# Reordering of the first token group across the tensor, scalar, GpSimd and vector streams, with warm-up matmuls added at the start

A Trainium2 kernel in raw Bass, reviewed for correctness before it was run.

## The reference

~~~python
import numpy as np
import jax
import jax.numpy as jnp
def _softmax(x, axis=-1):
    return jax.nn.softmax(x, axis=axis)
def _gelu(x):
    return jax.nn.gelu(x, approximate=True)
def _silu(x):
    return jax.nn.silu(x)
def _sigmoid(x):
    return jax.nn.sigmoid(x)
def _layernorm(x, axis=-1, eps=1e-05):
    m = jnp.mean(x, axis=axis, keepdims=True)
    v = jnp.var(x, axis=axis, keepdims=True)
    return (x - m) / jnp.sqrt(v + eps)
def _scatter_add(tgt, idx, src, axis=0):
    return tgt.at[idx].add(src)
def _segment_sum(src, seg, n):
    return jax.ops.segment_sum(src, seg, n)
kernel_name = 'mk_cond_seq_d1_seqx_r4_be7537'
def setup_inputs(seed: int=0):
    np.random.seed(seed)
    _w = jnp.asarray
    def _rec_inputs():
        import jax
        import jax.numpy as jnp
        _rk = jax.random.key(seed)
        x = -0.0002928 + 1 * jax.random.normal(jax.random.fold_in(_rk, 1), (32, 64, 256), jnp.float32)
        _lenS = 64 - jax.random.randint(jax.random.fold_in(_rk, 7), (32,), 0, max(1, 64 // 4) + 1, jnp.int32)
        _lenS2 = 64 - jax.random.randint(jax.random.fold_in(_rk, 8), (32,), 0, max(1, 64 // 4) + 1, jnp.int32)
        cond_1024 = 0.000887014 + 1.03683 * jax.random.normal(jax.random.fold_in(_rk, 11), (32, 256), jnp.float32)
        _validS = jnp.arange(64)[None, :] < _lenS[:, None]
        _validS2 = jnp.arange(64)[None, :] < _lenS2[:, None]
        _causal = jnp.tril(jnp.ones((64, 64), dtype=bool))
        mask_BxS_ik0 = jnp.where(jnp.broadcast_to(_validS[:, :], (32, 64)), 0, 1).astype(jnp.int32)
        return (x, cond_1024, mask_BxS_ik0)
    x, cond_1024, mask_BxS_ik0 = _rec_inputs()
    def _L0_cond_setup():
        import jax, jax.numpy as jnp
        import numpy as np
        EMBED = 256
        HEADS = 16
        HEAD_DIM = EMBED // HEADS
        MLP = 4 * EMBED
        EPS = 1e-06
        def _adaln(x, c, norm_w, scale_w, scale_b, shift_w, shift_b):
            sc = jax.nn.silu(c)
            shift = sc @ shift_w.T + shift_b
            scale = jnp.clip(sc @ scale_w.T + scale_b + 1.0, 0.1, 10.0)
            norm = jnp.maximum(jnp.linalg.norm(x, axis=-1, keepdims=True) * x.shape[-1] ** (-0.5), EPS)
            h = x / norm * norm_w
            return h * scale[:, None, :] + shift[:, None, :]
        def _attention(x, attention_mask, qkv_w, proj_w, proj_b):
            B, N, C = x.shape
            qkv = (x @ qkv_w.T).reshape(B, N, 3, HEADS, HEAD_DIM)
            q = qkv[:, :, 0].transpose(0, 2, 1, 3)
            k = qkv[:, :, 1].transpose(0, 2, 1, 3)
            v = qkv[:, :, 2].transpose(0, 2, 1, 3)
            attn = jnp.einsum('bhnd,bhmd->bhnm', q, k) * HEAD_DIM ** (-0.5)
            mask = attention_mask[:, None, None, :]
            attn = jnp.where(mask == 0, -jnp.inf, attn)
            all_inf = jnp.all(attn == -jnp.inf, axis=-1, keepdims=True)
            attn = jnp.where(all_inf, 0.0, attn)
            p = jax.nn.softmax(attn, axis=-1)
            out = jnp.einsum('bhnm,bhmd->bhnd', p, v).transpose(0, 2, 1, 3).reshape(B, N, C)
            return out @ proj_w.T + proj_b
        def _mlp(x, w1, b1, w2, b2):
            h = x @ w1.T + b1
            x1, x2 = jnp.split(h, 2, axis=-1)
            return jax.nn.silu(x1) * x2 @ w2.T + b2
        key = jax.random.key(seed)
        ks = jax.random.split(key, 16)
        B, N, C = (2, 512, EMBED)
        x = jax.random.normal(ks[0], (B, N, C), dtype=jnp.float32)
        c = jax.random.normal(ks[1], (B, C), dtype=jnp.float32)
        attention_mask = jax.random.randint(ks[2], (B, N), 0, 2, dtype=jnp.int32)
        s = 0.02
        params = {'norm_w': jnp.ones((C,), jnp.float32), 'scale_w': s * jax.random.normal(ks[3], (C, C), jnp.float32), 'scale_b': s * jax.random.normal(ks[4], (C,), jnp.float32), 'shift_w': s * jax.random.normal(ks[5], (C, C), jnp.float32), 'shift_b': s * jax.random.normal(ks[6], (C,), jnp.float32), 'qkv_w': s * jax.random.normal(ks[7], (3 * C, C), jnp.float32), 'proj_w': s * jax.random.normal(ks[8], (C, C), jnp.float32), 'proj_b': s * jax.random.normal(ks[9], (C,), jnp.float32), 'mlp_w1': s * jax.random.normal(ks[10], (2 * MLP, C), jnp.float32), 'mlp_b1': s * jax.random.normal(ks[11], (2 * MLP,), jnp.float32), 'mlp_w2': s * jax.random.normal(ks[12], (C, MLP), jnp.float32), 'mlp_b2': s * jax.random.normal(ks[13], (C,), jnp.float32)}
        return {'x': x, 'c': c, 'attention_mask': attention_mask, **params}
    _L0_cond_all = _L0_cond_setup()
    _L0_cond_in = {k: v for k, v in _L0_cond_all.items() if k in ('norm_w', 'scale_w', 'scale_b', 'shift_w', 'shift_b', 'qkv_w', 'proj_w', 'proj_b', 'mlp_w1', 'mlp_b1', 'mlp_w2', 'mlp_b2')}
    del _L0_cond_all
    return {'x': x, 'cond_1024': cond_1024, 'mask_BxS_ik0': mask_BxS_ik0, 'L0_cond_norm_w': _L0_cond_in['norm_w'], 'L0_cond_scale_w': _L0_cond_in['scale_w'], 'L0_cond_scale_b': _L0_cond_in['scale_b'], 'L0_cond_shift_w': _L0_cond_in['shift_w'], 'L0_cond_shift_b': _L0_cond_in['shift_b'], 'L0_cond_qkv_w': _L0_cond_in['qkv_w'], 'L0_cond_proj_w': _L0_cond_in['proj_w'], 'L0_cond_proj_b': _L0_cond_in['proj_b'], 'L0_cond_mlp_w1': _L0_cond_in['mlp_w1'], 'L0_cond_mlp_b1': _L0_cond_in['mlp_b1'], 'L0_cond_mlp_w2': _L0_cond_in['mlp_w2'], 'L0_cond_mlp_b2': _L0_cond_in['mlp_b2']}
def reference(x, cond_1024, mask_BxS_ik0, L0_cond_norm_w, L0_cond_scale_w, L0_cond_scale_b, L0_cond_shift_w, L0_cond_shift_b, L0_cond_qkv_w, L0_cond_proj_w, L0_cond_proj_b, L0_cond_mlp_w1, L0_cond_mlp_b1, L0_cond_mlp_w2, L0_cond_mlp_b2):
    import jax
    import jax.numpy as jnp
    def _L0_cond_ref(x, c, attention_mask, norm_w, scale_w, scale_b, shift_w, shift_b, qkv_w, proj_w, proj_b, mlp_w1, mlp_b1, mlp_w2, mlp_b2):
        import jax, jax.numpy as jnp
        import numpy as np
        EMBED = 256
        HEADS = 16
        HEAD_DIM = EMBED // HEADS
        MLP = 4 * EMBED
        EPS = 1e-06
        def _adaln(x, c, norm_w, scale_w, scale_b, shift_w, shift_b):
            sc = jax.nn.silu(c)
            shift = sc @ shift_w.T + shift_b
            scale = jnp.clip(sc @ scale_w.T + scale_b + 1.0, 0.1, 10.0)
            norm = jnp.maximum(jnp.linalg.norm(x, axis=-1, keepdims=True) * x.shape[-1] ** (-0.5), EPS)
            h = x / norm * norm_w
            return h * scale[:, None, :] + shift[:, None, :]
        def _attention(x, attention_mask, qkv_w, proj_w, proj_b):
            B, N, C = x.shape
            qkv = (x @ qkv_w.T).reshape(B, N, 3, HEADS, HEAD_DIM)
            q = qkv[:, :, 0].transpose(0, 2, 1, 3)
            k = qkv[:, :, 1].transpose(0, 2, 1, 3)
            v = qkv[:, :, 2].transpose(0, 2, 1, 3)
            attn = jnp.einsum('bhnd,bhmd->bhnm', q, k) * HEAD_DIM ** (-0.5)
            mask = attention_mask[:, None, None, :]
            attn = jnp.where(mask == 0, -jnp.inf, attn)
            all_inf = jnp.all(attn == -jnp.inf, axis=-1, keepdims=True)
            attn = jnp.where(all_inf, 0.0, attn)
            p = jax.nn.softmax(attn, axis=-1)
            out = jnp.einsum('bhnm,bhmd->bhnd', p, v).transpose(0, 2, 1, 3).reshape(B, N, C)
            return out @ proj_w.T + proj_b
        def _mlp(x, w1, b1, w2, b2):
            h = x @ w1.T + b1
            x1, x2 = jnp.split(h, 2, axis=-1)
            return jax.nn.silu(x1) * x2 @ w2.T + b2
        x = x + _attention(_adaln(x, c, norm_w, scale_w, scale_b, shift_w, shift_b), attention_mask, qkv_w, proj_w, proj_b)
        x = x + _mlp(_adaln(x, c, norm_w, scale_w, scale_b, shift_w, shift_b), mlp_w1, mlp_b1, mlp_w2, mlp_b2)
        return x
    x = _L0_cond_ref(x, cond_1024, mask_BxS_ik0, L0_cond_norm_w, L0_cond_scale_w, L0_cond_scale_b, L0_cond_shift_w, L0_cond_shift_b, L0_cond_qkv_w, L0_cond_proj_w, L0_cond_proj_b, L0_cond_mlp_w1, L0_cond_mlp_b1, L0_cond_mlp_w2, L0_cond_mlp_b2)
    return x
_drawn_inputs = setup_inputs
def setup_inputs(seed=0):
    import zlib
    import numpy as np
    out = dict(_drawn_inputs(seed))
    spreads = {'L0_cond_norm_w': (1.0, 0.6)}
    factors = {'L0_cond_scale_w': 3.961,
     'L0_cond_scale_b': 22.36,
     'L0_cond_shift_b': 8.0,
     'L0_cond_proj_b': 2.744,
     'L0_cond_mlp_b1': 8.0,
     'L0_cond_mlp_b2': 2.7}
    for name, (base, spread) in spreads.items():
        noise = np.random.default_rng([zlib.crc32(name.encode()), seed]).standard_normal(out[name].shape)
        drawn = base * np.exp(spread * noise) if base else spread * noise
        out[name] = jnp.asarray(drawn.astype(out[name].dtype))
    for name, factor in factors.items():
        out[name] = (out[name] * factor).astype(out[name].dtype)
    return out
~~~

## The kernel before

This version passed the check below.

Parts that the change does not touch are left out, as marked.

~~~python
from contextlib import ExitStack
import concourse.bass as bass
from concourse import mybir
F32 = mybir.dt.float32
F32R = mybir.dt.float32r
BF16 = mybir.dt.bfloat16
F16 = mybir.dt.float16
I32 = mybir.dt.int32
ALU = mybir.AluOpType
ACT = mybir.ActivationFunctionType
AX_X = mybir.AxisListType.X
P = 128
BATCH, SEQ, C = 32, 64, 256
HEADS = 16
D = C // HEADS
F = 4 * C
TILES = 4
GTOK = TILES * P
GROUPS = BATCH * SEQ // GTOK
BT = P // SEQ
BG = TILES * BT
NT = GROUPS * TILES
CK = C // P
HC = HEADS // CK
FJ = F // P
PAIRS = HEADS // 2
SCALE = float(D) ** -0.5
EPS = 1e-6
MASKED = -1.0e30
EXP_SHIFT = 9.7
VW = D + 1
WCH = 1024
QK_AT, V_AT = 0, CK * 2 * C
PR_AT = V_AT + CK * C
W1_AT = PR_AT + CK * C
W2_AT = W1_AT + CK * 2 * F
W_COLS = W2_AT + FJ * C
W_CHUNKS = W_COLS // WCH
W_LO_DVE = (0, 3, 4)
SCALE_B, SHIFT_B, NORM_W, MLP_B1 = 0, CK, 2 * CK, 3 * CK
VEC_COLS = 3 * CK + 2 * FJ
def block_kernel(nc, x, cond_t, mask, weights, mod_w, vecs, rows, out):
    x_v = x.rearrange("(g t p) c -> g p t c", g=GROUPS, t=TILES)
    out_v = out.rearrange("(n p) c -> n p c", p=P)
    with ExitStack() as ctx:
        def sb(name, shape, dt=F32):
            return ctx.enter_context(nc.sbuf_tensor(name, shape, dt))
        def ps(name, shape):
            return ctx.enter_context(nc.psum_tensor(name, shape, F32))
        def sem(name):
            return ctx.enter_context(nc.semaphore(name))
        w_hi = sb("w_hi", [P, W_COLS], F32R)
        w_lo = sb("w_lo", [P, W_COLS], F32R)
        w_raw = sb("w_raw", [P, 2, WCH])
        vec = sb("vec", [P, VEC_COLS])
        proj_b = sb("proj_b", [P, C])
        mlp_b2 = sb("mlp_b2", [P, C])
        ident = sb("ident", [P, P])
        head_rows = sb("head_rows", [P, HC])
        exp_shift = sb("exp_shift", [P, 1])
        neg_half = sb("neg_half", [P, TILES])
        cond = sb("cond", [P, CK, BATCH])
# ... lines 63 to 108 left out
        ps_p = ps("ps_p", [P, 2, 512])
        ps_c = ps("ps_c", [P, 2, 512])
        ps_m = ps("ps_m", [P, 2, 512])
        wqk = [w[:, QK_AT:V_AT].rearrange("p (k n) -> p k n", k=CK) for w in (w_hi, w_lo)]
# ... lines 113 to 117 left out
        PARTS = ((0, 0), (0, 1), (1, 0))
# ... lines 119 to 181 left out
            sp.dma_start(proj_b[:], rows[0:1, :].broadcast_to([P, C])).then_inc(rows_loaded, 16)
            for b in range(BT):
                src = mask.rearrange("(n b) k -> b n k", b=BT)[b:b + 1].broadcast_to([SEQ, NT, SEQ])
                sp.dma_start(mask_raw[b * SEQ:(b + 1) * SEQ], src).then_inc(mask_loaded, 16)
            sp.dma_start(mlp_b2[:], rows[1:2, :].broadcast_to([P, C])).then_inc(y_free, 16)
            for s in range(2, 5):
                load_w(s)
            load_x(1)
            for s in range(5, W_CHUNKS):
                load_w(s)
            def store_y(g):
                for t in range(TILES):
                    n = TILES * g + t
                    sp.wait_ge(ps_m_read, n + 2)
                    dst = out_v[n] if isinstance(n, int) else out_v[bass.ds(n, 1)].rearrange("a p c -> (a p) c")
                    sp.dma_start(dst, y[:, t, :]).then_inc(y_free, 16)
            with sp.Fori(1, GROUPS - 1) as g:
                load_x(g + 1)
                store_y(g - 1)
            store_y(GROUPS - 2)
            store_y(GROUPS - 1)
            sp.wait_ge(y_free, 16 * NT + 16)
        @block.tensor
        def _(pe):
            def product(dst, lhs, rhs, lhs_at, rhs_at, n):
                for k in range(n):
                    for a, b in PARTS:
                        last = pe.matmul(dst, lhs[a][:, k, lhs_at], rhs[b][:, k, rhs_at],
                                         start=(k == 0 and (a, b) == PARTS[0]),
                                         stop=(k == n - 1 and (a, b) == PARTS[-1]))
                return last
            def modulation():
                pe.wait_ge(cond_silu, 1)
                pe.wait_ge(mod_loaded, 16)
                for s in range(2):
                    for m in range(CK):
                        for k in range(CK):
                            last = pe.matmul(ps_m[:, s, m * BATCH:(m + 1) * BATCH],
                                             mod_sb[:, s, k, m * P:(m + 1) * P], cond[:, k, :],
                                             start=(k == 0), stop=(k == CK - 1))
                    last.then_inc(mod_done, 1)
            def x_transposed(g, bank=ps_p):
                if bank is ps_m:
                    pe.wait_ge(v_rest_done, TILES)
                elif not is0(g):
                    pe.wait_ge(p_lo_done, 2 * TILES * g)
                for t in range(TILES):
                    pe.wait_ge(x_normed, TILES * g + t + 1)
                    for c in range(CK):
                        last = pe.transpose(bank[:, c, t * P:(t + 1) * P], x_nrm[:, t, c * P:(c + 1) * P], ident[:])
                        if t == TILES - 1:
                            last.then_inc(xt_done, 1)
            def k_proj(g):
                pe.wait_ge(h1_lo_done, CK * g + CK)
                for c in range(CK):
                    if not is0(g):
                        pe.wait_ge(s_masked, 2 * TILES * g - 1 + c)
                    product(ps_s[:, c, :], wqk, h1, slice(C + c * P, C + (c + 1) * P), slice(0, GTOK), CK)\
                        .then_inc(k_done, 1)
            def q_proj(g):
                for c in range(CK):
                    pe.wait_ge(k_copied, CK * g + c + 1)
                    product(ps_s[:, c, :], wqk, h1, slice(c * P, (c + 1) * P), slice(0, GTOK), CK)\
                        .then_inc(q_done, 1)
            def v_proj(g, t):
                n = TILES * g + t
                if is0(g) and t < 2:
# ... lines 249 to 258 left out
                product(v_bank(g, t), h1, wv, slice(t * P, (t + 1) * P), slice(0, C), CK).then_inc(v_done, 1)
            def scores(g, t):
                n = TILES * g + t
                pe.wait_ge(q_copied, CK * g + CK)
                for c in range(CK):
# ... lines 264 to 266 left out
                    for b in range(BT):
                        last = pe.matmul(ps_s[b * SEQ:(b + 1) * SEQ, c, :],
                                         q_t[:, c, t * P + b * SEQ:t * P + (b + 1) * SEQ],
                                         k_diag[:, t % 2, c, b, :], start=True, stop=True)
                    last.then_inc(s_done, 1)
            def p_transposed(g, t):
# ... lines 273 to 280 left out
                for half in range(2):
                    for j in range(4):
                        at = (half * 4 + j) * P
                        last = pe.transpose(ps_p[:, half, j * P:(j + 1) * P], s_sb[:, t % 2, at:at + P], ident[:])
                    last.then_inc(pt_done, 1)
            def p_times_v(g, t):
                n = TILES * g + t
                pe.wait_ge(vdiag_built, 4 * n + 4)
# ... lines 289 to 293 left out
                for half in range(2):
                    pe.wait_ge(p_lo_done, 2 * n + half + 1)
                    for j in range(4):
                        pair = half * 4 + j
                        dst = ps_c[:, half, 0:BT * 4 * 2 * VW]\
                            .rearrange("p (b j n) -> p b j n", b=BT, j=4)[:, :, j, :]
                        terms = [(p_hi, 0), (p_hi, 1), (p_hi, 2), (p_lo, 0), (p_lo, 1)]
# ... lines 301 to 305 left out
            def o_transposed(g, t):
                pe.wait_ge(o_done, 2 * (TILES * g + t) + 2)
                for c in range(CK):
                    last = pe.transpose(ps_c[:, 0, c * P:(c + 1) * P], o_sb[:, c * P:(c + 1) * P], ident[:])
                last.then_inc(ot_done, 1)
            def projection(g, t):
                pe.wait_ge(o_lo_done, TILES * g + t + 1)
                o_v = [o[:, :].rearrange("p (k n) -> p k n", k=CK) for o in o_t]
                product(ps_c[:, 1, 0:C], o_v, wpr, slice(0, P), slice(0, C), CK).then_inc(proj_done, 1)
            def x1_transposed(g):
                pe.wait_ge(x1_normed, TILES * g + TILES)
                pe.wait_ge(o_lo_done, TILES * g + TILES)
                pe.wait_ge(x1_done, TILES * g + TILES)
                for c in range(CK):
                    for t in range(TILES):
                        last = pe.transpose(ps_c[:, c, t * P:(t + 1) * P], x1_nrm[:, t, c * P:(c + 1) * P], ident[:])
                    last.then_inc(x1t_done, 1)
            def mlp_gate(m, j, bank=ps_m, ahead=0):
# ... lines 324 to 339 left out
                    pe.wait_ge(gate_read, FJ * m + FJ)
                elif t == 1:
                    pe.wait_ge(up_read, FJ * m + FJ)
                else:
                    pe.wait_ge(ps_m_read, n)
                for j in range(FJ):
                    if t == 0:
                        pe.wait_ge((g_lo_even, g_lo_odd)[j % 2], FJ // 2 * m + j // 2 + 1)
                    for a, b in PARTS:
                        last = pe.matmul(ps_m[:, t % 2, 0:C], g_t[a][:, j, t * P:(t + 1) * P], w2[b][:, j, :],
                                         start=(j == 0 and (a, b) == PARTS[0]),
                                         stop=(j == FJ - 1 and (a, b) == PARTS[-1]))
                last.then_inc(down_done, 1)
            def stage_x(g, m):
                for t in range(TILES):
                    mlp_gate(m, 2 * t)
                    p_transposed(g, t)
                    mlp_up(m, 2 * t)
                    mlp_gate(m, 2 * t + 1)
                    p_times_v(g, t)
                    mlp_up(m, 2 * t + 1)
                    o_transposed(g, t)
                    if t + 2 < TILES:
                        v_proj(g, t + 2)
                        scores(g, t + 2)
                    projection(g, t)
            def first_group():
                p_transposed(0, 0)
                for t in range(TILES):
                    if t + 2 < TILES:
                        v_proj(0, t + 2)
                        scores(0, t + 2)
                    if t == 2:
                        x_transposed(1, ps_m)
                    if t == 3:
                        q_proj(1)
                    p_times_v(0, t)
                    if t == 3:
                        v_proj(1, 0)
                    o_transposed(0, t)
                    if t + 1 < TILES:
                        p_transposed(0, t + 1)
                    if t == 3:
                        scores(1, 0)
                    projection(0, t)
                    if t == 2:
                        k_proj(1)
                v_proj(1, 1)
                x1_transposed(0)
                scores(1, 1)
            def stage_y(g, m, more):
                if more:
                    x_transposed(g + 1)
                mlp_down(m, 0)
                mlp_down(m, 1)
                if more:
                    k_proj(g + 1)
                x1_transposed(g)
                if more:
                    q_proj(g + 1)
                mlp_down(m, 2)
                if more:
                    v_proj(g + 1, 0)
                    scores(g + 1, 0)
                mlp_down(m, 3)
                if more:
                    v_proj(g + 1, 1)
                    scores(g + 1, 1)
            pe.wait_ge(ident_ready, 2)
            modulation()
            x_transposed(0)
            wait_w_lo(pe, 0)
            k_proj(0)
            wait_w_lo(pe, 1)
            v_proj(0, 0)
            q_proj(0)
            v_proj(0, 1)
            scores(0, 0)
            scores(0, 1)
            pe.wait_ge(vdiag_ready, 1)
            first_group()
            wait_w_lo(pe, W_CHUNKS - 1)
            wait_w_lo(pe, max(W_LO_DVE))
            with pe.Fori(1, GROUPS - 1) as g:
                stage_x(g, g - 1)
                stage_y(g, g - 1, True)
            last = GROUPS - 1
            stage_x(last, last - 1)
            stage_y(last, last - 1, False)
            for j in range(FJ):
                mlp_gate(last, j, (ps_m, ps_s)[j % 2], 1)
                mlp_up(last, j, (ps_m, ps_s)[j % 2], 1)
            for t in range(TILES):
                mlp_down(last, t)
        @block.scalar
        def _(act):
            act.dma_start(cond[:], cond_t).then_inc(cond_loaded, 16)
            act.dma_start(mod_sb, mod_w).then_inc(mod_loaded, 16)
            act.wait_ge(consts_ready, 2)
            act.activation(table_warm[:], exp_shift[:], ACT.Exp)
            act.wait_ge(cond_loaded, 16)
            act.activation(cond_tanh[:], cond[:], ACT.Tanh, scale=0.5).then_inc(cond_tanh_done, 1)
            def w_split_hi(s):
                act.wait_ge(w_loaded[s % 2], 16 * (s // 2 + 1))
                act.activation(w_hi[:, s * WCH:(s + 1) * WCH], w_raw[:, s % 2, :], ACT.Copy)\
# ... lines 445 to 490 left out
            def v_placed(g, t):
# ... lines 492 to 497 left out
                for b in range(BT):
                    for hp in range(2):
                        act.activation(v_diag[hp * SEQ:(hp + 1) * SEQ, t % 2, :, :, b, hp, 0:D],
                                       v_part[b * SEQ:(b + 1) * SEQ, :, :, hp, :].rearrange("p i j d -> p j i d"),
                                       ACT.Copy).then_inc(vdiag_built, 1)
            def exps(g, t):
                n = TILES * g + t
                act.wait_ge(max_subtracted, n + 1)
# ... lines 506 to 515 left out
            def o_first(g, t):
                n = TILES * g + t
                act.wait_ge(ot_done, n + 1)
                if not is0(n):
                    act.wait_ge(proj_done, n)
                act.activation(o_hi[:], ps_c[:, 0, 0:C], ACT.Copy).then_inc(o_hi_done, 1)
            def x1_squares(g, t):
                n = TILES * g + t
                act.wait_ge(x1_done, n + 1)
                if not is0(g):
                    act.wait_ge(x1t_done, CK * g)
                act.activation(x1_nrm[:, t, :], x1[:, t, :], ACT.Square, scale=1.0 / 16.0,
                               accum_out=x1_ssq[:, t:t + 1]).then_inc(x1_squared, 1)
            def x1_norm(g, t):
                act.wait_ge(x1_inverted, TILES * g + t + 1)
                act.wait_ge(x1_squared, TILES * g + t + 1)
# ... lines 532 to 540 left out
                    .then_inc(gate_read, 1)
            def g_first(m, j):
                n = FJ * m + j
                act.wait_ge(g_done, n + 1)
                act.activation(g_hi[:, j, :], gate[:, j % 2, :], ACT.Copy).then_inc(g_hi_done, 1)
            def stage_x(g, m, more):
                for t in range(TILES):
                    gate_parts(m, 2 * t)
                    p_first(g, t)
                    if t > 0:
                        x1_squares(g, t - 1)
                    if t + 1 < TILES:
                        v_placed(g, t + 1)
                    gate_parts(m, 2 * t + 1)
                    g_first(m, 2 * t)
                    if t > 0:
                        x1_norm(g, t - 1)
                    if more and t == 3:
                        x_norms(g + 1)
                    o_first(g, t)
                    if t + 1 < TILES:
                        exps(g, t + 1)
                    g_first(m, 2 * t + 1)
                    if t + 2 < TILES:
                        v_first(g, t + 2)
                    if more and t == 2:
                        x_squares(g + 1)
            def first_group():
                for t in range(TILES):
                    p_first(0, t)
                    if t + 1 < TILES:
                        v_placed(0, t + 1)
                    if t == 0:
                        w_split_hi(4)
                    if t + 1 < TILES:
                        exps(0, t + 1)
                    if t + 2 < TILES:
                        v_first(0, t + 2)
                    if t > 0:
                        x1_squares(0, t - 1)
                    if t == 0:
                        x_squares(1)
                    if t == 1:
                        x_norms(1)
                    if t == 3:
                        q_copy(1)
                    o_first(0, t)
                    if t > 0:
                        x1_norm(0, t - 1)
                    if t == 1:
                        w_split_hi(5)
                    if t == 2:
                        h1_parts(1)
                        w_split_hi(6)
                        k_copy(1)
                v_first(1, 0)
                x1_squares(0, TILES - 1)
                v_placed(1, 0)
                x1_norm(0, TILES - 1)
                w_split_hi(7)
                exps(1, 0)
                h2_parts(0)
                v_first(1, 1)
            def stage_y(g, more):
                if more:
                    h1_parts(g + 1)
                x1_squares(g, TILES - 1)
                x1_norm(g, TILES - 1)
                if more:
                    k_copy(g + 1)
                h2_parts(g)
                if more:
                    q_copy(g + 1)
                    v_first(g + 1, 0)
                    v_placed(g + 1, 0)
                    exps(g + 1, 0)
                    v_first(g + 1, 1)
            x_squares(0)
            x_norms(0)
            w_split_hi(1)
            h1_parts(0)
            w_split_hi(2)
            k_copy(0)
            v_first(0, 0)
            q_copy(0)
            v_placed(0, 0)
            v_first(0, 1)
            w_split_hi(3)
            exps(0, 0)
            first_group()
            act.wait_ge(half_b1_ready, 1)
            with act.Fori(1, GROUPS - 1) as g:
                stage_x(g, g - 1, True)
                stage_y(g, True)
            last = GROUPS - 1
            stage_x(last, last - 1, False)
# ... lines 637 to 643 left out
        def _(pool):
            pool.memset(ident[:], 0.0).then_inc(ident_ready, 1)
            pool.memset(neg_half[:], -0.5).then_inc(consts_ready, 1)
            pool.memset(exp_shift[:], EXP_SHIFT).then_inc(consts_ready, 1)
            pool.wait_ge(ident_ready, 1)
            pool.affine_select(out=ident[:], in_=ident[:], compare_op=ALU.not_equal, fill=1.0, base=0,
                               pattern=[[-1, P]], channel_multiplier=1).then_inc(ident_ready, 1)
            def x_power(g):
# ... lines 652 to 661 left out
            def k_diagonal(g, t, chunks=range(CK)):
                n = TILES * g + t
                for c in chunks:
# ... lines 665 to 671 left out
                    pool.tensor_tensor(dst, src, of_head, ALU.mult).then_inc(kdiag_built, 1)
            def subtract_max(g, t):
                n = TILES * g + t
                pool.wait_ge(max_done, n + 1)
# ... lines 676 to 682 left out
                    pool.wait_ge(x1_inverted, n - TILES + 1)
                pool.tensor_tensor(x1_pow[:, t:t + 1], x1_ssq[:, t:t + 1], neg_half[:, t:t + 1], ALU.pow)\
                    .then_inc(x1_powed, 1)
            def y_bias(g, t):
                n = TILES * g + t
                pool.wait_ge(x1_done, n + 1)
                pool.wait_ge(y_free, 16 * TILES * g + 16)
                pool.tensor_tensor(y[:, t, :], x1[:, t, :], mlp_b2[:], ALU.add).then_inc(y_biased, 1)
            def g_second(m, j):
                pool.wait_ge(g_hi_done, FJ * m + j + 1)
                pool.tensor_tensor(g_lo[:, j, :], gate[:, j % 2, :], g_hi[:, j, :].bitcast(F32), ALU.subtract)\
                    .then_inc(g_lo_odd, 1)
            def w_split_lo(s):
                pool.wait_ge(w_hi_done, s)
                cols = slice(s * WCH, (s + 1) * WCH)
                pool.tensor_tensor(w_lo[:, cols], w_raw[:, s % 2, :], w_hi[:, cols].bitcast(F32), ALU.subtract)\
                    .then_inc(w_lo_pool, 1)
            def stage_x(g, m, more):
                for t in range(TILES):
                    y_bias(m, t)
                    if t > 0:
                        x1_power(g, t - 1)
                    if more and t == 3:
                        x_power(g + 1)
                    if t + 2 < TILES:
                        k_diagonal(g, t + 2)
                    if t + 1 < TILES:
                        subtract_max(g, t + 1)
                    g_second(m, 2 * t + 1)
            def first_group():
                for t in range(TILES):
                    if t + 1 < TILES:
                        subtract_max(0, t + 1)
                    if t == 0:
                        k_diagonal(0, 3)
                        x_power(1)
                    if t > 0:
                        x1_power(0, t - 1)
                    if t == 1:
                        w_split_lo(5)
                    if t == 2:
                        w_split_lo(6)
                    if t == 3:
                        k_diagonal(1, 0)
                        k_diagonal(1, 1)
                x1_power(0, TILES - 1)
                subtract_max(1, 0)
                w_split_lo(7)
                x_bias(1)
            def stage_y(g, more):
                x1_power(g, TILES - 1)
                if more:
                    k_diagonal(g + 1, 0)
                    k_diagonal(g + 1, 1)
                    x_bias(g + 1)
                    subtract_max(g + 1, 0)
            pool.wait_ge(consts_ready, 1)
            x_power(0)
            pool.wait_ge(rows_loaded, 16)
            x_bias(0)
            w_split_lo(1)
            w_split_lo(2)
            pool.wait_ge(heads_ready, 1)
            k_diagonal(0, 1)
            k_diagonal(0, 2, range(0, 1))
            subtract_max(0, 0)
            k_diagonal(0, 2, range(1, CK))
            first_group()
            with pool.Fori(1, GROUPS - 1) as g:
                stage_x(g, g - 1, True)
                stage_y(g, True)
            last = GROUPS - 1
            stage_x(last, last - 1, False)
            stage_y(last, False)
            for t in range(TILES):
                y_bias(last, t)
            for j in range(1, FJ, 2):
                g_second(last, j)
        @block.vector
        def _(dve):
            dve.memset(v_diag[:], 0.0).then_inc(mask_step, 1)
            dve.wait_ge(ident_ready, 2)
            dve.wait_ge(mask_step, 1)
            def masks():
                dve.wait_ge(mask_loaded, 16 * BT)
                dve.tensor_scalar(mask_add[:], mask_raw, 0, None, ALU.is_equal).then_inc(mask_step, 1)
                dve.wait_ge(mask_step, 2)
                dve.tensor_reduce(all_masked[:], mask_add[:], AX_X, ALU.min).then_inc(mask_step, 1)
                dve.wait_ge(mask_step, 3)
                dve.tensor_scalar(score_mul[:], all_masked[:], -SCALE, SCALE, ALU.mult, ALU.add)\
                    .then_inc(mask_step, 1)
                dve.tensor_tensor(mask_add[:], mask_add[:], all_masked[:].unsqueeze(2).broadcast_to([P, NT, SEQ]),
                                  ALU.subtract).then_inc(mask_step, 1)
                dve.wait_ge(mask_step, 5)
                dve.tensor_scalar(mask_add[:], mask_add[:], MASKED, None, ALU.mult).then_inc(mask_step, 1)
                dve.wait_ge(mask_step, 6)
            def w_split_hi(s):
                dve.wait_ge(w_loaded[s % 2], 16 * (s // 2 + 1))
                dve.tensor_copy(w_hi[:, s * WCH:(s + 1) * WCH], w_raw[:, s % 2, :]).then_inc(w_qk_hi_done, 1)
# ... lines 782 to 837 left out
            def adaln2(g, more):
                if more:
                    dve.wait_ge(h1_lo_done, CK * (g + 2))
                adaln(g, ps_c, x1t_done, h2_scaled, h2_full)
                adaln_second(g, h2_hi, h2_hi_done, h2_lo, h2_lo_done)
            flat = lambda i: v_part[:, i].rearrange("p j h d -> p (j h d)")
            def v_second(g, t):
                n = TILES * g + t
                dve.wait_ge(v1_done, n + 1)
                if not is0(n):
                    dve.wait_ge(v3_done, n)
                dve.tensor_tensor(v_rest[:], v_bank(g, t), flat(0), ALU.subtract).then_inc(v_rest_done, 1)
            def v_third(g, t):
                n = TILES * g + t
                dve.wait_ge(v_rest_done, n + 1)
# ... lines 853 to 855 left out
            heads = lambda ap: ap.rearrange("p (h k) -> p h k", k=SEQ)
            def scores_masked(g, t):
                n = TILES * g + t
                if isinstance(n, int) and n < 2:
# ... lines 860 to 862 left out
                for c in range(CK):
                    dve.wait_ge(s_done, 2 * n + c + 1)
                    dve.scalar_tensor_tensor(out=heads(s_sb[:, t % 2, c * 512:(c + 1) * 512]),
                                             in0=heads(ps_s[:, c, :]), scalar=score_mul[:, bass.ds(n, 1)],
                                             in1=mask_add[:, bass.ds(n, 1), :].broadcast_to([P, HC, SEQ]),
                                             op0=ALU.mult, op1=ALU.add).then_inc(s_masked, 1)
            def scores_max(g, t):
                n = TILES * g + t
                dve.wait_ge(s_masked, 2 * n + 2)
                dve.tensor_reduce(s_max[:, t % 2, :], heads(s_sb[:, t % 2, :]), AX_X, ALU.max).then_inc(max_done, 1)
            def p_second(g, t):
# ... lines 874 to 876 left out
                for half in range(2):
                    dve.wait_ge(p_hi_done, 2 * n + half + 1)
                    js = slice(half * 4, half * 4 + 4)
                    dve.tensor_tensor(p_lo[:, js, :].rearrange("p j q -> p (j q)"), ps_p[:, half, :],
                                      p_hi[:, js, :].rearrange("p j q -> p (j q)"), ALU.subtract)\
                        .then_inc(p_lo_done, 1)
            def normalise_o(g, t):
                n = TILES * g + t
                dve.wait_ge(pv_done, n + 1)
                if not is0(n):
                    dve.wait_ge(ot_done, n)
                pv = [ps_c[b * SEQ:(b + 1) * SEQ, :, b * HC * VW:(b + 1) * HC * VW]
                      .rearrange("p c (h d) -> p c h d", d=VW) for b in range(BT)]
                for b in range(BT):
                    dve.reciprocal(sum_inv[b * SEQ:(b + 1) * SEQ], pv[b][:, :, :, D]).then_inc(sum_inverted, 1)
                for b in range(BT):
                    dve.wait_ge(sum_inverted, 2 * n + b + 1)
                    rows_ = slice(b * SEQ, (b + 1) * SEQ)
                    dve.tensor_tensor(o_sb[rows_, :].rearrange("p (c h d) -> p c h d", c=CK, h=HC), pv[b][:, :, :, 0:D],
                                      sum_inv[rows_].unsqueeze(3).broadcast_to([SEQ, CK, HC, D]), ALU.mult)\
                        .then_inc(o_done, 1)
            def o_second(g, t):
                n = TILES * g + t
                dve.wait_ge(o_hi_done, n + 1)
                dve.tensor_tensor(o_lo[:], ps_c[:, 0, 0:C], o_hi[:].bitcast(F32), ALU.subtract)\
                    .then_inc(o_lo_done, 1)
            def x1_add(g, t):
                n = TILES * g + t
                dve.wait_ge(proj_done, n + 1)
                dve.wait_ge(x_biased, n + 1)
                if not is0(g):
                    dve.wait_ge(y_biased, n - TILES + 1)
                dve.tensor_tensor(x1[:, t, :], ps_c[:, 1, 0:C], x_res[:, t, :], ALU.add).then_inc(x1_done, 1)
            def x_clamp(g):
                if not is0(g):
# ... lines 912 to 939 left out
                dve.wait_ge(down_done, n + 1)
                dve.wait_ge(y_biased, n + 1)
                dve.tensor_tensor(y[:, t, :], ps_m[:, t % 2, 0:C], y[:, t, :], ALU.add).then_inc(ps_m_read, 1)
            def stage_x(g, m, more):
                for t in range(TILES):
                    if 0 < t < TILES - 1:
                        v_second(g, t + 1)
                    if t > 0:
                        x1_add(g, t - 1)
                    if t + 1 < TILES:
                        scores_masked(g, t + 1)
                        v_third(g, t + 1)
                    p_second(g, t)
                    gate_up(m, 2 * t)
                    if t + 1 < TILES:
                        scores_max(g, t + 1)
                    if t > 0:
                        x1_clamp(g, t - 1)
                    if more and t == 3:
                        x_clamp(g + 1)
                    gated(m, 2 * t)
                    normalise_o(g, t)
                    if t >= 2:
                        o_second(g, t)
                    g_second(m, 2 * t)
                    gate_up(m, 2 * t + 1)
                    gated(m, 2 * t + 1)
                    if t < 2:
                        o_second(g, t)
            def first_group():
                for t in range(TILES):
                    if t + 1 < TILES:
                        scores_masked(0, t + 1)
                    if t > 0:
                        o_second(0, t - 1)
                    if t + 1 < TILES:
                        scores_max(0, t + 1)
                        v_third(0, t + 1)
                    if t > 0:
                        x1_add(0, t - 1)
                    if t == 0:
                        w_split_lo(3)
                    p_second(0, t)
                    if t == 1:
                        x_clamp(1)
                    if t == 2:
                        adaln1(1, ps_m)
                    normalise_o(0, t)
                    if t > 0:
                        x1_clamp(0, t - 1)
                    if t == 0:
                        w_split_lo(4)
                    if t + 2 < TILES:
                        v_second(0, t + 2)
                    if t == 2:
                        h1_second(1)
                v_second(1, 0)
                v_third(1, 0)
                o_second(0, TILES - 1)
                x1_add(0, TILES - 1)
                scores_masked(1, 0)
                scores_max(1, 0)
                x1_clamp(0, TILES - 1)
                adaln2(0, True)
                v_second(1, 1)
            def stage_y(g, m, more):
                x1_add(g, TILES - 1)
                if more:
                    adaln1(g + 1)
                    h1_second(g + 1)
                x1_clamp(g, TILES - 1)
                y_add(m, 0)
                y_add(m, 1)
                adaln2(g, more)
                y_add(m, 2)
                if more:
                    v_second(g + 1, 0)
                    v_third(g + 1, 0)
                    scores_masked(g + 1, 0)
                    scores_max(g + 1, 0)
                y_add(m, 3)
                if more:
                    v_second(g + 1, 1)
            cond_silu_()
            dve.tensor_reduce(head_rows[:], ident[:].rearrange("p (h d) -> p h d", d=D), AX_X, ALU.add)\
                .then_inc(heads_ready, 1)
            for hp in range(2):
                for b in range(BT):
                    last = dve.memset(v_diag[hp * SEQ:(hp + 1) * SEQ, :, :, 0, b, hp, D], 1.0)
            last.then_inc(vdiag_ready, 1)
            x_clamp(0)
            w_split_hi(0)
            w_split_lo(0)
            modulation()
            adaln1(0)
            h1_second(0)
            masks()
            dve.wait_ge(heads_ready, 1)
            for c in range(CK):
                dve.wait_ge(k_copied, c + 1)
                dve.tensor_tensor(k_diag[:, 0, c].rearrange("p b (h k) -> p b h k", h=HC),
                                  k_t[:, c, 0:P].rearrange("p (b k) -> p b k", b=BT).unsqueeze(2)
                                  .broadcast_to([P, BT, HC, SEQ]),
                                  head_rows[:].unsqueeze(1).unsqueeze(3).broadcast_to([P, BT, HC, SEQ]), ALU.mult)\
                    .then_inc(kdiag_first, 1)
            v_second(0, 0)
            v_third(0, 0)
            dve.tensor_scalar(half_b1[:], vec[:, MLP_B1:MLP_B1 + FJ], 0.5, None, ALU.mult).then_inc(half_b1_ready, 1)
            scores_masked(0, 0)
            scores_max(0, 0)
            v_second(0, 1)
            first_group()
            with dve.Fori(1, GROUPS - 1) as g:
                stage_x(g, g - 1, True)
                stage_y(g, g - 1, True)
            last = GROUPS - 1
            stage_x(last, last - 1, False)
            stage_y(last, last - 1, False)
            for j in range(FJ):
                gate_up(last, j, (ps_m, ps_s)[j % 2])
                gated(last, j)
                if j % 2 == 0:
                    g_second(last, j)
            for t in range(TILES):
                y_add(last, t)
def kernel(x, cond_1024, mask_BxS_ik0, L0_cond_norm_w, L0_cond_scale_w, L0_cond_scale_b, L0_cond_shift_w,
           L0_cond_shift_b, L0_cond_qkv_w, L0_cond_proj_w, L0_cond_proj_b, L0_cond_mlp_w1, L0_cond_mlp_b1,
           L0_cond_mlp_w2, L0_cond_mlp_b2):
    import numpy as np
    import concourse.bacc as bacc
    from concourse.bass_utils import run_bass_kernel_spmd
    def by_input(w):
        w = np.asarray(w)
        return w.T.reshape(-1, P, w.shape[0]).transpose(1, 0, 2).reshape(P, -1)
    def columns(v):
        return np.asarray(v).reshape(-1, P).T
    qkv = np.asarray(L0_cond_qkv_w)
    arrays = {
        "x": np.asarray(x).reshape(BATCH * SEQ, C),
        "cond_t": np.asarray(cond_1024).T.reshape(CK, P, BATCH).transpose(1, 0, 2),
        "mask": np.asarray(mask_BxS_ik0),
        "weights": np.concatenate([by_input(qkv[:2 * C]), by_input(qkv[2 * C:]), by_input(L0_cond_proj_w),
                                   by_input(L0_cond_mlp_w1), by_input(L0_cond_mlp_w2)], axis=1),
# ... lines 1083 to 1089 left out
    for name, a in arrays.items():
        arrays[name] = np.ascontiguousarray(a)
        args[name] = nc.dram_tensor(name, a.shape, mybir.dt.from_np(a.dtype), kind="ExternalInput").ap()
    args["out"] = nc.dram_tensor("out", (BATCH * SEQ, C), F32, kind="ExternalOutput").ap()
# ... lines 1094 to 1097 left out
~~~

## The change

The change shortens the start of the kernel, where group 0 runs attention with no MLP of an earlier group to fill the gaps. Short runs of matmuls on `ident` keep the tensor engine busy so that its clock rises before the first projections. In `first_group` the scores, maxima and max subtraction run one tile further ahead: tile 1 moves in front of the loop, and each trip prepares tile `t + 2`. The V split, the residual add and the x1 normalisation are moved so that each engine reaches the critical attention steps earlier.

~~~diff
--- before.py
+++ after.py
@@ -27,8 +27,9 @@
 SCALE = float(D) ** -0.5
 EPS = 1e-6
 MASKED = -1.0e30
 EXP_SHIFT = 9.7
+WARM = 10
 VW = D + 1
 WCH = 1024
 QK_AT, V_AT = 0, CK * 2 * C
 PR_AT = V_AT + CK * C
@@ -209,8 +210,11 @@
                         last = pe.matmul(dst, lhs[a][:, k, lhs_at], rhs[b][:, k, rhs_at],
                                          start=(k == 0 and (a, b) == PARTS[0]),
                                          stop=(k == n - 1 and (a, b) == PARTS[-1]))
                 return last
+            def keep_warm():
+                for _ in range(WARM):
+                    pe.matmul(ps_c[:, 0, 0:P], ident[:], ident[:], start=True, stop=True)
             def modulation():
                 pe.wait_ge(cond_silu, 1)
                 pe.wait_ge(mod_loaded, 16)
                 for s in range(2):
@@ -367,24 +371,24 @@
                 p_transposed(0, 0)
                 for t in range(TILES):
                     if t + 2 < TILES:
                         v_proj(0, t + 2)
-                        scores(0, t + 2)
                     if t == 2:
                         x_transposed(1, ps_m)
+                    p_times_v(0, t)
+                    if t + 2 < TILES:
+                        scores(0, t + 2)
                     if t == 3:
                         q_proj(1)
-                    p_times_v(0, t)
-                    if t == 3:
-                        v_proj(1, 0)
                     o_transposed(0, t)
                     if t + 1 < TILES:
                         p_transposed(0, t + 1)
                     if t == 3:
-                        scores(1, 0)
+                        v_proj(1, 0)
                     projection(0, t)
                     if t == 2:
                         k_proj(1)
+                scores(1, 0)
                 v_proj(1, 1)
                 x1_transposed(0)
                 scores(1, 1)
             def stage_y(g, m, more):
@@ -405,10 +409,12 @@
                 if more:
                     v_proj(g + 1, 1)
                     scores(g + 1, 1)
             pe.wait_ge(ident_ready, 2)
+            keep_warm()
             modulation()
             x_transposed(0)
+            keep_warm()
             wait_w_lo(pe, 0)
             k_proj(0)
             wait_w_lo(pe, 1)
             v_proj(0, 0)
@@ -568,28 +574,24 @@
             def first_group():
                 for t in range(TILES):
                     p_first(0, t)
                     if t + 1 < TILES:
+                        exps(0, t + 1)
                         v_placed(0, t + 1)
-                    if t == 0:
-                        w_split_hi(4)
-                    if t + 1 < TILES:
-                        exps(0, t + 1)
                     if t + 2 < TILES:
                         v_first(0, t + 2)
-                    if t > 0:
-                        x1_squares(0, t - 1)
+                    if t < 2:
+                        w_split_hi(t + 4)
                     if t == 0:
                         x_squares(1)
                     if t == 1:
                         x_norms(1)
+                    if t > 0:
+                        x1_squares(0, t - 1)
+                        x1_norm(0, t - 1)
                     if t == 3:
                         q_copy(1)
                     o_first(0, t)
-                    if t > 0:
-                        x1_norm(0, t - 1)
-                    if t == 1:
-                        w_split_hi(5)
                     if t == 2:
                         h1_parts(1)
                         w_split_hi(6)
                         k_copy(1)
@@ -710,13 +712,13 @@
                         subtract_max(g, t + 1)
                     g_second(m, 2 * t + 1)
             def first_group():
                 for t in range(TILES):
-                    if t + 1 < TILES:
-                        subtract_max(0, t + 1)
                     if t == 0:
                         k_diagonal(0, 3)
                         x_power(1)
+                    if t + 2 < TILES:
+                        subtract_max(0, t + 2)
                     if t > 0:
                         x1_power(0, t - 1)
                     if t == 1:
                         w_split_lo(5)
@@ -746,8 +748,9 @@
             k_diagonal(0, 1)
             k_diagonal(0, 2, range(0, 1))
             subtract_max(0, 0)
             k_diagonal(0, 2, range(1, CK))
+            subtract_max(0, 1)
             first_group()
             with pool.Fori(1, GROUPS - 1) as g:
                 stage_x(g, g - 1, True)
                 stage_y(g, True)
@@ -967,37 +970,34 @@
                     if t < 2:
                         o_second(g, t)
             def first_group():
                 for t in range(TILES):
-                    if t + 1 < TILES:
-                        scores_masked(0, t + 1)
-                    if t > 0:
-                        o_second(0, t - 1)
-                    if t + 1 < TILES:
-                        scores_max(0, t + 1)
-                        v_third(0, t + 1)
-                    if t > 0:
-                        x1_add(0, t - 1)
                     if t == 0:
                         w_split_lo(3)
                     p_second(0, t)
                     if t == 1:
                         x_clamp(1)
                     if t == 2:
                         adaln1(1, ps_m)
-                    normalise_o(0, t)
                     if t > 0:
                         x1_clamp(0, t - 1)
+                        if t + 1 < TILES:
+                            v_third(0, t + 1)
+                    normalise_o(0, t)
+                    if t + 2 < TILES:
+                        v_second(0, t + 2)
+                        scores_masked(0, t + 2)
+                    if t == 3:
+                        v_second(1, 0)
+                        v_third(1, 0)
+                    o_second(0, t)
                     if t == 0:
                         w_split_lo(4)
                     if t + 2 < TILES:
-                        v_second(0, t + 2)
+                        scores_max(0, t + 2)
                     if t == 2:
                         h1_second(1)
-                v_second(1, 0)
-                v_third(1, 0)
-                o_second(0, TILES - 1)
-                x1_add(0, TILES - 1)
+                    x1_add(0, t)
                 scores_masked(1, 0)
                 scores_max(1, 0)
                 x1_clamp(0, TILES - 1)
                 adaln2(0, True)
@@ -1047,8 +1047,11 @@
             dve.tensor_scalar(half_b1[:], vec[:, MLP_B1:MLP_B1 + FJ], 0.5, None, ALU.mult).then_inc(half_b1_ready, 1)
             scores_masked(0, 0)
             scores_max(0, 0)
             v_second(0, 1)
+            scores_masked(0, 1)
+            scores_max(0, 1)
+            v_third(0, 1)
             first_group()
             with dve.Fori(1, GROUPS - 1) as g:
                 stage_x(g, g - 1, True)
                 stage_y(g, g - 1, True)
~~~

## The check

The check is the build for the chip, then a run in the instruction-level simulator with its race detector on. The run must end, and the outputs must be finite and agree with the reference within bounds. The ways it can end:

A. it passes
B. a data race: two accesses to the same memory (SBUF, PSUM or DRAM) that nothing orders, a PSUM bank conflict among them
C. a semaphore race: a wait that different increments can meet, or an increment or clear that is not ordered with a wait and can change what the wait sees
D. deadlock or hang: instructions wait on each other for ever, whether the build finds the cycle, the simulator stops, or the run times out
E. NaN or inf turns up in an output or on the way
F. wrong values: finite, but they differ from the reference by more than the check allows
G. a read of memory that was never written or still holds another tile's data, or an access out of bounds
H. the build refuses the kernel: no space, an operand or instruction that the hardware rules do not allow, or a check of the builder such as low-precision accumulation
I. the chip stops the program with an error

## The review, before the run

The kernel places every wait by hand, so a reorder has two risks: a lost ordering, or a cycle among the four in-order streams.

**Checked and found safe**
- `keep_warm` writes `ps_c[:, 0, 0:P]`. Nothing reads that bank before `p_times_v(0, 0)`, which is later on the same engine. `ident` is complete after `pe.wait_ge(ident_ready, 2)`. Shape and dtype match the existing fp32 transposes.
- Tile 1 in front of the loop: `scores(0, 1)` is issued before PE's `first_group`, so `s_done` reaches 4. DVE's `scores_masked(0, 1)` and Pool's `subtract_max(0, 1)` can both complete. `s_max[:, 1]` has no earlier user.
- `v_rest`: each `v_second(n)` still follows `v_third(n-1)` on DVE. On ACT each `v_first(n)` still follows `v_placed(n-1)`.
- `ps_s`: `scores(0, 2)` needs `s_masked` at 3 and 4, and the preamble supplies both.
- Trip 0 completes. Pool's `x_power(1)` gets its squares from ACT, whose `exps(0, 1)`, `v_placed(0, 1)` and `v_first(0, 2)` are all satisfiable. DVE reaches `scores_max(0, 2)` and `x1_add(0, 0)`, so `max_done` = 3 and `v3_done` = 2.

**Trip t = 1, engine by engine**
- DVE: `p_second(0,1)`, `x_clamp(1)`, `x1_clamp(0,0)`, `v_third(0,2)`, `normalise_o(0,1)`, `v_second(0,3)`, `scores_masked(0,3)`, `o_second(0,1)`, `scores_max(0,3)`, `x1_add(0,1)`.
- Pool: `subtract_max(0,3)`, `x1_power(0,0)`, `w_split_lo(5)`.
- ACT: `p_first(0,1)`, `exps(0,2)`, `v_placed(0,2)`, `v_first(0,3)`, `w_split_hi(5)`, `x_norms(1)`, `x1_squares(0,0)`, `x1_norm(0,0)`, `o_first(0,1)`.

**Cycle one, Pool and DVE**
- `x1_clamp(0, 0)` consumes the result of `x1_power(0, 0)`. Its body is left out, but `x1_powed` is incremented there and the clamp is the natural waiter, needing 1.
- Pool reaches `x1_power(0, 0)` only after `subtract_max(0, 3)`, which does `pool.wait_ge(max_done, n + 1)`, that is `max_done >= 4`.
- The fourth increment comes from `scores_max(0, 3)`. DVE issues that after `x1_clamp(0, 0)` in the same trip. `max_done` stays at 3.

In the old order this did not close. Pool's trip 1 waited only for `subtract_max(0, 2)`, and DVE ran `scores_max(0, 2)` at the top of that trip, before `x1_clamp(0, 0)`.

**Cycle two, ACT, Pool and DVE**
- ACT now runs `v_placed(0, 2)` before `x1_squares(0, 0)`, as it did before. `v_placed(0, 2)` reads all parts of `v_part`, so it must wait for `v_third(0, 2)`, `v3_done >= 3`.
- DVE now issues `v_third(0, 2)` under `if t > 0:` just after `x1_clamp(0, t - 1)`. The clamp needs `x1_power(0, 0)`, and that needs the squares in `x1_ssq` from `x1_squares(0, 0)`.
- So ACT waits for DVE's `v_third`, which sits behind a clamp that needs ACT's later squares. Previously `v_third(0, 2)` preceded the clamp. This cycle remains even if Pool's two calls are swapped.

**State at the stop**
DVE waits at `x1_clamp(0, 0)` with `x1_powed` = 0. Pool waits at `subtract_max(0, 3)`. ACT waits at `v_placed(0, 2)`. PE can finish `p_times_v(0, 1)` and `scores(0, 3)`, then waits in `o_transposed(0, 1)` for `o_done >= 4` with 2 counted. No DMA can supply any of these counts.

**Other failures**
No buffer used before this point loses its ordering, so an earlier race looks unlikely. Numerics are untouched.

The least trusted place is `x1_clamp(0, t - 1)` on DVE, ahead of `v_third(0, t + 1)` and `scores_max(0, t + 2)`. The remaining doubt is only the hidden bodies of `x1_clamp` and `v_placed`.

A 3%, B 2%, C 1%, D 92%, E 0.5%, F 0.5%, G 0.5%, H 0.5%, I 0%.

Forecast: D.

## The result

The version deadlocked.

~~~text
DeadlockException: Deadlock detected!
simulate(): machine quiescent with 18 timeline(s) still parked — deadlock:
  core 0 I-2183: parked on SemWait { wait: SyncWait { sync_type: semaphore, id: 150, ant_name: Some("v3_done"), wait_mode: sem_ge_imm, wait_value: Some(3), wait_reg: None }, receive_overhead_ns: 4 }
  core 0 I-2808: parked on SemWait { wait: SyncWait { sync_type: semaphore, id: 140, ant_name: Some("max_done"), wait_mode: sem_ge_imm, wait_value: Some(4), wait_reg: None }, receive_overhead_ns: 35 }
  core 0 I-2810: parked on DeviceAcquire { device: Engine { engine: Pool, component: WAIT_STAGE }, role: OTHER, parts: DeviceParts { mask: 65535, mode: 0 } }
  core 0 I-2812: parked on DeviceAcquire { device: Engine { engine: Pool, component: WAIT_STAGE }, role: OTHER, parts: DeviceParts { mask: 65535, mode: 0 } }
  core 0 I-2814: parked on DeviceAcquire { device: Engine { engine: Pool, component: WAIT_STAGE }, role: OTHER, parts: DeviceParts { mask: 65535, mode: 0 } }
  core 0 I-2816: parked on DeviceAcquire { device: Engine { engine: Pool, component: WAIT_STAGE }, role: OTHER, parts: DeviceParts { mask: 65535, mode: 0 } }
  core 0 I-2818: parked on DeviceAcquire { device: Engine { engine: Pool, component: WAIT_STAGE }, role: OTHER, parts: DeviceParts { mask: 65535, mode: 0 } }
  core 0 I-2820: parked on DeviceAcquire { device: Engine { engine: Pool, component: WAIT_STAGE }, role: OTHER, parts: DeviceParts { mask: 65535, mode: 0 } }
  core 0 I-3208: parked on SemWait { wait: SyncWait { sync_type: semaphore, id: 161, ant_name: Some("x1_powed"), wait_mode: sem_ge_imm, wait_value: Some(1), wait_reg: None }, receive_overhead_ns: 7 }
  core 0 I-3210: parked on DeviceAcquire { device: Engine { engine: DVE, component: WAIT_STAGE }, role: OTHER, parts: DeviceParts { mask: 65535, mode: 0 } }
  core 0 I-3212: parked on DeviceAcquire { device: Engine { engine: DVE, component: WAIT_STAGE }, role: OTHER, parts: DeviceParts { mask: 65535, mode: 0 } }
  core 0 I-3214: parked on DeviceAcquire { device: Engine { engine: DVE, component: WAIT_STAGE }, role: OTHER, parts: DeviceParts { mask: 65535, mode: 0 } }
  core 0 I-404: parked on DeviceAcquire { device: Engine { engine: PE, component: WAIT_STAGE }, role: OTHER, parts: DeviceParts { mask: 65535, mode: 0 } }
  core 0 I-404: parked on SemWait { wait: SyncWait { sync_type: semaphore, id: 154, ant_name: Some("o_done"), wait_mode: sem_ge_imm, wait_value: Some(4), wait_reg: None }, receive_overhead_ns: 29 }
[cut]
~~~

## The repair

A later version passed the same check. Against the failing version:

~~~diff
--- before.py
+++ after.py
@@ -710,22 +710,22 @@
                         k_diagonal(g, t + 2)
                     if t + 1 < TILES:
                         subtract_max(g, t + 1)
                     g_second(m, 2 * t + 1)
             def first_group():
                 for t in range(TILES):
                     if t == 0:
                         k_diagonal(0, 3)
                         x_power(1)
+                    if t > 0:
+                        x1_power(0, t - 1)
                     if t + 2 < TILES:
                         subtract_max(0, t + 2)
-                    if t > 0:
-                        x1_power(0, t - 1)
                     if t == 1:
                         w_split_lo(5)
                     if t == 2:
                         w_split_lo(6)
                     if t == 3:
                         k_diagonal(1, 0)
                         k_diagonal(1, 1)
                 x1_power(0, TILES - 1)
                 subtract_max(1, 0)
@@ -972,23 +972,23 @@
             def first_group():
                 for t in range(TILES):
                     if t == 0:
                         w_split_lo(3)
                     p_second(0, t)
                     if t == 1:
                         x_clamp(1)
                     if t == 2:
                         adaln1(1, ps_m)
+                    if 0 < t < TILES - 1:
+                        v_third(0, t + 1)
+                    normalise_o(0, t)
                     if t > 0:
                         x1_clamp(0, t - 1)
-                        if t + 1 < TILES:
-                            v_third(0, t + 1)
-                    normalise_o(0, t)
                     if t + 2 < TILES:
                         v_second(0, t + 2)
                         scores_masked(0, t + 2)
                     if t == 3:
                         v_second(1, 0)
                         v_third(1, 0)
                     o_second(0, t)
                     if t == 0:
                         w_split_lo(4)
~~~

## Which parts matter

Each of these was run through the same check:

- only the part of the repair at lines 719 to 722 (from `if t + 2 < TILES:`) of the failing version: deadlocked, as before
- only the part of the repair at lines 981 to 985 (from `if t > 0:`) of the failing version: deadlocked, as before

## Why

The fault lies in the order of work in trip `t = 1` of `first_group` on three engines. Each engine works through its stream in order, so a wait also holds back everything written behind it.

Code order in that trip of the failing version:
- **DVE:** `p_second(0, 1)`, `x_clamp(1)`, `x1_clamp(0, 0)`, `v_third(0, 2)`, `normalise_o(0, 1)`, then `v_second(0, 3)`, `scores_masked(0, 3)`, `o_second(0, 1)`, `scores_max(0, 3)`.
- **Pool:** `subtract_max(0, 3)`, then `x1_power(0, 0)`.
- **ACT:** `p_first(0, 1)`, `exps(0, 2)`, `v_placed(0, 2)`, then, further down, `x1_squares(0, 0)`.

Two cycles close.

**First cycle, Pool and DVE.** `subtract_max(0, 3)` waits for `max_done` at `n + 1` = 4. The preamble and trip 0 supply three increments, for tiles 0, 1 and 2. The fourth comes from `scores_max(0, 3)`, which stands behind `x1_clamp(0, 0)` on DVE. The clamp waits for `x1_powed` 1, and the instruction that raises it, in `x1_power(0, 0)`, stands behind `subtract_max(0, 3)` on Pool. The tool shows both ends: `max_done` with value 4 and `x1_powed` with value 1.

**Second cycle, ACT, DVE and Pool.** The tool shows a wait for `v3_done` at 3. The third increment comes from `v_third(0, 2)`, behind the same clamp. The clamp needs `x1_power(0, 0)`, which reads the `x1_ssq` that `x1_squares(0, 0)` writes. ACT issues those squares only after `v_placed(0, 2)`. The bodies of `v_placed` and `x1_clamp` and the increment in `v_third` are left out, and the message names no engine for this wait. DVE is already parked on `x1_powed`, so ACT's `v_placed(0, 2)` is the fitting waiter, by inference.

The wait for `o_done` at 4 is a consequence: it is `o_transposed(0, 1)`, and `normalise_o(0, 1)` is behind the clamp. The Pool and DVE lines on `WAIT_STAGE` are instructions queued behind the parked ones.

In the version before, Pool's trip 1 ran `subtract_max(0, 2)` ahead of `x1_power(0, 0)`. DVE issued `scores_max(0, 2)` and `v_third(0, 2)` before `x1_clamp(0, 0)`, so neither cycle closed. Running the maxima one tile further ahead moved Pool's wait to tile 3, whose maximum comes after the clamp. Placing `v_third` under the clamp closed the other.

**The repair.** The Pool part puts `x1_power(0, t - 1)` before `subtract_max(0, t + 2)`, so `x1_powed` no longer depends on the fourth `max_done`. That opens the first cycle. The DVE part puts `v_third(0, t + 1)` before `x1_clamp(0, t - 1)`, so ACT can pass `v_placed` and reach the squares. That opens the second. Each part alone deadlocked as before and both together passed, as two separate cycles predict. This is a cure: it changes the order of issue and removes no wait.

By the code order and the inferred wait of `v_placed`, the second cycle would also have closed in trip `t = 2`, with `v_placed(0, 3)`, `v_third(0, 3)` and `x1_clamp(0, 1)`. The run stopped before that trip. Pool has no `subtract_max(0, t + 2)` in that trip, so the first cycle belongs to trip 1 only.

`keep_warm`, the PE reorder, the ACT reorder and the preamble's work for tile 1 all stay in the passing version. None of them needed undoing.

The evidence does not settle whether the clamp also had to move behind `normalise_o`. The visible order puts `normalise_o` in neither cycle. Moving `v_third` alone together with the Pool swap was not run. Four of the 18 parked timelines are cut from the message.

## On a chip

The same wait would never be met on a chip, so the kernel would hang there and end in a runtime timeout. This rests on the code's in-order streams and on the Trainium skill's "Debugging Trainium Hangs", which names unsatisfiable semaphore waits as a cause of hangs. It was not run on a chip.

## The review in hindsight

The review was right, in letter and in cause. The deciding step was writing out trip 1 for DVE, Pool and ACT in code order and putting numbers on the waits: "`max_done >= 4`", "`v3_done >= 3`" and `x1_powed` needing 1. All three appear in the tool's message with those values. Its prediction that PE stops in `o_transposed(0, 1)` "for `o_done >= 4` with 2 counted" also matches the wait that was printed.

It found both cycles and said of the second: "This cycle remains even if Pool's two calls are swapped." The run with only the Pool part bears that out. The bodies of `x1_clamp` and `v_placed` were left out. The review inferred their waits from what they consume, said so, and gave them as the remaining doubt. No real flaw stands out.

## What to carry to other kernels

When work is moved a tile further ahead on one in-order engine, list the affected trip of every engine in code order and write the semaphore value beside each wait. For each moved wait, find the instruction that makes the needed increment, then check what that instruction stands behind on its own engine and whether that in turn needs anything behind the moved wait. After finding one cycle, keep looking: here two shared a single clamp, and curing either alone still deadlocked.
